# A change to a kernel

A Trainium2 kernel in raw Bass. Each change is traced through the code before it is run; then its result is given, and at the end why.

## The inputs

From the reference program:

~~~python
kernel_name = 'mk_vit_tower_d1_tok_img768_r4_afa6cb'
~~~

The reference program's inputs, by name, type and shape:

~~~text
x: float32 [8, 3, 128, 128]
L0_tok_ln_gamma: float32 [3840]
L0_tok_ln_beta: float32 [3840]
L0_tok_w: float32 [3840, 192]
L0_tok_b: float32 [192]
L0_attn_qkv_w: float32 [576, 192]
L0_attn_qkv_b: float32 [576]
L0_attn_out_w: float32 [192, 192]
L0_attn_out_b: float32 [192]
L0_ffn_router_w: float32 [8, 192]
L0_ffn_w1: float32 [8, 192, 768]
L0_ffn_b1: float32 [8, 768]
L0_ffn_w2: float32 [8, 768, 192]
L0_ffn_b2: float32 [8, 192]
~~~

## The kernel

This version passes the check below. Parts that the changes do not touch are left out, as marked.

~~~python
from contextlib import ExitStack
import concourse.bass as bass
from concourse import mybir
F32 = mybir.dt.float32
F32R = mybir.dt.float32r
U32 = mybir.dt.uint32
ALU = mybir.AluOpType
ACT = mybir.ActivationFunctionType
AX_X = mybir.AxisListType.X
P = 128
PATCH = 16
LN_EPS = 1e-5
HEADS = 12
STRIDE = 8
NEG = -1e30
def vit_tower(nc, x, tok_gamma, tok_beta, tok_w, tok_b, qkv_w, qkv_b, out_w, out_b,
              router_w, w1, b1, w2, b2, out):
    B, C, IMG, _ = x.shape
    D = tok_w.shape[1]
    E, _, F = w1.shape
    GRID = IMG // PATCH
    S = GRID * GRID
    T = B * S
    TT = T // P
    HD = D // HEADS
    NK = S // STRIDE
    SHIFTS = 5
    FEAT = SHIFTS * C * PATCH * PATCH
    QR = PATCH // 2
    REM = D - P
    FC = F // P
    SPAN = 3 * D + D + E
    OUT0, ROUT0 = 3 * D, 4 * D
    WROWS = 96
    HALO = 112
    NX = 8
    LMH = 2 * D + 2
    HIGH0 = D + 2
    STAGE = 2 * F + FC * D
    assert (D, HD, S, T, E, F) == (192, 16, 64, 512, 8, 768)
    with ExitStack() as ctx:
        def sb(name, shape, dt=F32):
            return ctx.enter_context(nc.sbuf_tensor(name, shape, dt))
        def sem(name):
            return ctx.enter_context(nc.semaphore(name))
        ps = ctx.enter_context(nc.psum_tensor("ps", [P, 8, 512], F32))
# ... lines 47 to 125 left out
        qkv = shifted[:, 0:TT * 5 * D].rearrange("p (t n) -> p t n", t=TT)
        kv = qkv[:, :, D:].rearrange("p t (s n) -> p t s n", s=2)
        vbd = shifted[:, TT * 5 * D:TT * 5 * D + B * D].rearrange("p (b n) -> p b n", b=B)
        G, TG = 2, 2 * P
# ... lines 130 to 137 left out
        NS = NK + 2
# ... lines 139 to 150 left out
        NG = 4
# ... lines 152 to 157 left out
        gs = sb("gs", [P, 4, TT])
        gates = sb("gates", [P, TT, E])
        gt = halo[0:E, 0:T].rearrange("e (t p) -> e t p", t=TT)
        lgt = halo[0:E, T:2 * T]
        d_gb, d_halo_w, d_tokb, d_rows, d_small, d_bqk, d_out = (
            sem(n) for n in ("d_gb", "d_halo_w", "d_tokb", "d_rows", "d_small", "d_bqk", "d_out"))
        d_img = [sem(f"d_img{c}") for c in range(C)]
        d_wsh = [[sem(f"d_wsh{half}_{s}") for s in range(SHIFTS)] for half in range(2)]
        d_stage = [sem("d_stage0"), sem("d_stage1")]
        s_prevps, s_prev = sem("s_prevps"), sem("s_prev")
        c_edge, c_pick, c_halo0, c_gath0, c_pool, c_band, c_shiftm, c_ones, c_mask, c_euler = (
            sem(n) for n in ("c_edge", "c_pick", "c_halo0", "c_gath0", "c_pool", "c_band", "c_shiftm", "c_ones",
                             "c_mask", "c_euler"))
        s_gbps, s_gb, s_m, s_gather = (sem(n) for n in ("s_gbps", "s_gb", "s_m", "s_gather"))
        s_tile = [sem(f"s_tile{c}") for c in range(C)]
        s_xt, s_xhi, s_xlo, s_xsq = (sem(n) for n in ("s_xt", "s_xhi", "s_xlo", "s_xsq"))
        s_ht, s_hcopy, s_hedge, s_hhi, s_hlo, s_hsq = (
            sem(n) for n in ("s_ht", "s_hcopy", "s_hedge", "s_hhi", "s_hlo", "s_hsq"))
        s_merge, s_whi, s_wlo = (sem(n) for n in ("s_merge", "s_whi", "s_wlo"))
        s_wdup, s_watps, s_wathi, s_watlo = (sem(n) for n in ("s_wdup", "s_watps", "s_wathi", "s_watlo"))
        s_beta, s_bias, s_emb, s_sumsq, s_meansq = (sem(n) for n in ("s_beta", "s_bias", "s_emb", "s_sumsq", "s_meansq"))
        s_first, s_betapart, s_sqpart = (sem(n) for n in ("s_first", "s_betapart", "s_sqpart"))
        s_stat, s_pow, s_u, s_urow = (sem(n) for n in ("s_stat", "s_pow", "s_u", "s_urow"))
# ... lines 181 to 183 left out
        s_qt, s_qtsb, s_kst, s_ktsb, s_kbd = (sem(n) for n in ("s_qt", "s_qtsb", "s_kst", "s_ktsb", "s_kbd"))
        s_vssb, s_vps, s_vbd = (sem(n) for n in ("s_vssb", "s_vps", "s_vbd"))
        s_tok, s_vtok, s_qk = (sem(n) for n in ("s_tok", "s_vtok", "s_qk"))
        s_prod, s_near, s_sps, s_sc, s_mx, s_sub, s_exp, s_rden = (
            sem(n) for n in ("s_prod", "s_near", "s_sps", "s_sc", "s_mx", "s_sub", "s_exp", "s_rden"))
# ... lines 189 to 196 left out
        s_mm1, s_gelu, s_ghi, s_glo, s_mm2 = (sem(n) for n in ("s_mm1", "s_gelu", "s_ghi", "s_glo", "s_mm2"))
        s_w1hi, s_w2hi, s_w1m, s_w1lo, s_w2lo = (
            sem(n) for n in ("s_w1hi", "s_w2hi", "s_w1m", "s_w1lo", "s_w2lo"))
        s_evl, s_acc, s_dve = (sem(n) for n in ("s_evl", "s_acc", "s_dve"))
        block = ctx.enter_context(nc.Block())
        XB = [1, 2, 3, 4, 5, 6]
        HB = [1, 2, 3, 4]
        WB = [5, 6, 7, 5]
        EMB0, SQB, UB, BETAB = 1, 6, 0, 7
        NTB, QB, KB, VB, SB = (6, 5), 7, 6, (0, 2, 3, 5), (6, 7)
        PREVB = (1, 4)
        PTB, PVB, ATB, OB, N2B = (6, 2), (0, 1), (3, 4), (5, 6), (7, 4)
        RB = 5
        EARLY = 2
        LAG = 3
        HPB = [0, 1, 2, 3]
        GTB = HPB[(2 * FC - LAG - 1) % 4]
        AB = [4, 5, 6, 7]
        WGROUPS = [(0, 0, 4, 0), (1, 0, 4, 0), (0, 4, 4, 384), (1, 4, 4, 384)]
        XGROUPS = 2 * C
        OFF = [0, 1, -1, PATCH, -PATCH]
        def pieces(first, last):
            cut = first + (last - first) // 16 * 16
            return [(first, cut)] + [(cut, last)] * (cut < last)
        def loads_of(half, s):
            lo = half * P + OFF[s]
            return 16 * len(pieces(max(0, lo), min(2 * P, lo + P)))
        def gather_halo(k):
            px = img.rearrange("p c q (w x) -> p w c q x", x=PATCH)
            q_edge = QR - 1 if k == 0 else 0
            nc.vector.tensor_copy(halo_g[:, k, 1:GRID, 0:3 * QR].rearrange("p w (c q) -> p w c q", c=C),
                                  px[:, 0:GRID - 1, :, :, PATCH - 1]).then_inc(s_gather, 1)
            nc.vector.tensor_copy(halo_g[:, k, 0:GRID - 1, 3 * QR:6 * QR].rearrange("p w (c q) -> p w c q", c=C),
                                  px[:, 1:GRID, :, :, 0]).then_inc(s_gather, 1)
            nc.vector.tensor_copy(halo_g[:, k, :, 64:HALO].rearrange("p w (c x) -> p w c x", c=C),
                                  px[:, :, :, q_edge, :]).then_inc(s_gather, 1)
        GATHERS = 3
        def retile(copy_op, c):
            copy_op(tiles[c], img[:, c].rearrange("p q (w x) -> p w q x", x=PATCH)).then_inc(s_tile[c], 1)
        def split_low(pool, e, slot):
            split_low_w1(pool, e, slot)
            split_low_w2(pool, e, slot)
        def split_low_w1(pool, e, slot):
            st, ws = staged[slot], wsplit[slot]
            pool.wait_ge(s_w1hi, e * 2 + 1)
            nc.gpsimd.tensor_tensor(ws[:, W1L:W1L + F], st[:, 0:F], ws[:, W1H:W1H + F].bitcast(F32),
                                    ALU.subtract).then_inc(s_w1m, 1)
            pool.wait_ge(s_w1m, e + 1)
            pool.wait_ge(s_w1hi, e * 2 + 2)
            nc.gpsimd.tensor_tensor(ws[REM:P, W1R:W1R + F], st[REM:P, F:2 * F],
                                    ws[REM:P, W1R:W1R + F].bitcast(F32), ALU.subtract).then_inc(s_w1lo, 1)
            pool.wait_ge(s_w1lo, e + 1)
        def split_low_w2(pool, e, slot):
            st, ws = staged[slot], wsplit[slot]
            pool.wait_ge(s_w1lo, e + 1)
            pool.wait_ge(s_w2hi, e * 2 + 2)
            w2v = ws[:, W2S:].rearrange("p (c n) -> p c n", c=FC)
            nc.gpsimd.tensor_tensor(w2v[:, :, 0:D], st[:, 2 * F:].rearrange("p (c n) -> p c n", c=FC),
                                    w2v[:, :, D:].bitcast(F32), ALU.subtract).then_inc(s_w2lo, 1)
        def copy(o, a):
            return nc.scalar.activation(o, a, ACT.Copy)
        def split_high(slot, part):
            st, ws = staged[slot], wsplit[slot]
            if part < 2:
                to = (W1H, W1R)[part]
                copy(ws[:, to:to + F], st[:, part * F:(part + 1) * F]).then_inc(s_w1hi, 1)
            else:
                c = slice((part - 2) * FC // 2, (part - 1) * FC // 2)
                copy(ws[:, W2S:].rearrange("p (c n) -> p c n", c=FC)[:, c, D:],
                     st[:, 2 * F:].rearrange("p (c n) -> p c n", c=FC)[:, c]).then_inc(s_w2hi, 1)
        def small_dmas(sp):
            def every(ap):
                return ap.unsqueeze(0).broadcast_to([P, ap.shape[0]])
# ... lines 270 to 275 left out
            for n, (o, m) in enumerate(((0, P), (P, REM), (D, P), (D + P, REM))):
                sp.dma_start(bqk[0:m, n:n + 1], qkv_b[o:o + m].unsqueeze(1),
                             allow_slow_non_contiguous=True).then_inc(d_bqk, 16)
            for rows, n, o in ((slice(0, P), 0, 2 * D), (slice(0, REM), 1, 2 * D + P), (slice(REM, P), 1, 2 * D + P)):
                sp.dma_start(bias_v[rows, n:n + 1], qkv_b[o:o + rows.stop - rows.start].unsqueeze(1),
                             allow_slow_non_contiguous=True).then_inc(d_bqk, 16)
            sp.dma_start(b2sb[:], b2).then_inc(d_bqk, 16)
        SMALL_DMAS, BQK_DMAS = 4, 8
        def triple(dst, x_of, w_of, x_stationary):
            order = ((0, 0), (0, 1), (1, 0), (2, 2), (3, 2)) if x_stationary else \
                ((0, 0), (1, 0), (0, 1), (2, 2), (3, 2))
            for n, (a, b) in enumerate(order):
                lhs, rhs = (x_of(a), w_of(b)) if x_stationary else (w_of(b), x_of(a))
                mm = nc.tensor.matmul(dst, lhs, rhs, start=(n == 0), stop=(n == 4))
            return mm
        HALO_W_DMAS = 3 * C
        def load_expert(sp, e, slot):
            st = staged[slot]
            w1e, w2e = w1[bass.ds(e, 1)], w2[bass.ds(e, 1)]
            sp.dma_start(st[:, 0:F], w1e[:, 0:P, :].rearrange("o p f -> (o p) f")).then_inc(d_stage[slot], 16)
            for half in range(2):
                sp.dma_start(st[half * REM:half * REM + REM, F:2 * F],
                             w1e[:, P:D, :].rearrange("o p f -> (o p) f")).then_inc(d_stage[slot], 16)
            sp.dma_start(st[:, 2 * F:].rearrange("p (c n) -> p c n", c=FC),
                         w2e.rearrange("o (c p) n -> (o p) c n", p=P)).then_inc(d_stage[slot], 16)
        STAGE_DMAS = 4
        @block.sync
        def _(sp):
# ... lines 304 to 308 left out
            for half in range(2):
                for s in range(SHIFTS):
                    lo = half * P + OFF[s]
                    first, last = max(0, lo), min(2 * P, lo + P)
                    for a, z in pieces(first, last):
                        sp.dma_start(wsh[a - lo:z - lo, s, half],
                                     wv[a:z, s * C * D:(s + 1) * C * D]).then_inc(d_wsh[half][s], 16)
# ... lines 316 to 321 left out
                above_below = bass.AP(tensor=tok_w.tensor, offset=(3 * C + c) * D,
                                      ap=[[SHIFTS * C * D, PATCH], [last_row * D, 2], [1, D]])
                sp.dma_start(w_halo[64 + PATCH * c:64 + PATCH * (c + 1)], above_below).then_inc(d_halo_w, 16)
            sp.dma_start(tokb_row[:], tok_b.unsqueeze(0)).then_inc(d_tokb, 16)
            small_dmas(sp)
            sp.wait_ge(s_xt, XGROUPS)
            load_expert(sp, 0, 0)
            sp.wait_ge(s_ht, 4)
            load_expert(sp, 1, 1)
            with sp.Fori(1, E // 2) as i:
                for slot in range(2):
                    sp.wait_ge(s_w1lo, i * 2 + slot - 1)
                    sp.wait_ge(s_w2lo, i * 2 + slot - 1)
                    load_expert(sp, i * 2 + slot, slot)
            for t in range(TT):
                sp.wait_ge(s_acc, E * TT + t + 1)
                sp.dma_start(out[t * 2:t * 2 + 2].rearrange("b s d -> (b s) d"),
                             acc[:, t]).then_inc(d_out, 16)
            sp.wait_ge(d_out, 16 * TT)
        @block.gpsimd
        def _(pool):
            nc.gpsimd.memset(gb_nat[:, :, 2, :], 1.0).then_inc(c_ones, 1)
            step = [0]
            def then(ins):
                step[0] += 1
                ins.then_inc(c_pool, 1)
                pool.wait_ge(c_pool, step[0])
# ... lines 349 to 394 left out
                                         group8[:, :].unsqueeze(1).broadcast_to([P, NK, 8]), ALU.mult))
            then(nc.gpsimd.memset(near[:], 0.0))
            then(nc.gpsimd.affine_select(out=near[:], in_=near[:], compare_op=ALU.not_equal, fill=NEG,
                                         base=0, pattern=[[-1, 2], [-8, 16]], channel_multiplier=1))
            then(nc.gpsimd.affine_select(out=near[:, 1], in_=near[:, 1], compare_op=ALU.not_equal, fill=NEG,
                                         base=0, pattern=[[-S, 16]], channel_multiplier=1))
            for e in range(E):
                nc.gpsimd.memset(iota_e[:, e:e + 1], float(e)).then_inc(c_mask, 1)
            pool.wait_ge(s_wlo, 3)
            split_low_w1(pool, 0, 0)
            def rstd(which, g):
                pool.wait_ge(s_ve, which * G + g + 1)
                nc.gpsimd.tensor_tensor(rs[:, which, 2 * g:2 * g + 2], ve[:, which, 2 * g:2 * g + 2],
                                        neg_half[:, 0:2], ALU.pow).then_inc(s_rs, 1)
            pool.wait_ge(c_ones, 3)
            for g in range(G):
                ts = slice(2 * g, 2 * g + 2)
                pool.wait_ge(s_stat, g + 1)
                nc.gpsimd.tensor_tensor(st4[:, 5, ts], st4[:, 4, ts], neg_half[:, ts], ALU.pow).then_inc(s_pow, 1)
# ... lines 414 to 418 left out
            def near_values(g):
                ts = slice(2 * g, 2 * g + 2)
                pool.wait_ge(s_exp, g + 1)
                for s in range(2):
                    nc.gpsimd.tensor_tensor(part_sum[g][:, s].rearrange("p t (g d) -> p t g d", d=HD),
                                            kv[:, ts, s, D:].rearrange("p t (g d) -> p t g d", d=HD),
                                            pr[:, ts, NK + s].unsqueeze(3).broadcast_to([P, 2, HEADS, HD]),
                                            ALU.mult).then_inc(s_nvp, 1)
                pool.wait_ge(s_nvp, 2 * g + 2)
                nc.gpsimd.tensor_tensor(part_sum[g][:, 0], part_sum[g][:, 0], part_sum[g][:, 1],
                                        ALU.add).then_inc(s_nv, 1)
            pool.wait_ge(s_vtok, TT)
            pool.wait_ge(s_prev, TT)
            near_values(0)
            near_values(1)
            pool.wait_ge(s_nv, G)
            pool.wait_ge(s_row, 1)
            pool.wait_ge(s_h, TT)
            pool.wait_ge(s_watps, 4)
            nc.gpsimd.tensor_tensor(hb[:], h[:], const_row[:, :].unsqueeze(1).broadcast_to([P, TT, D]),
                                    ALU.add).then_inc(s_hb, 1)
            split_low_w1(pool, 1, 1)
# ... lines 441 to 450 left out
        def _(act):
# ... lines 452 to 455 left out
            act.wait_ge(d_img[1], 16)
            retile(copy, 1)
            for g in range(XGROUPS):
                c, wh = g // 2, g % 2
# ... lines 460 to 468 left out
            for k in range(2):
                for wh in range(2):
                    act.wait_ge(s_ht, 2 * k + wh + 1)
                    src = ps[:, HB[2 * k + wh], :].rearrange("p (w y h b) -> p h b y w", w=4, b=B, h=2)
                    dst = x_halo[:, k].rearrange("p (b y w) -> p b y w", b=B, y=GRID)[:, :, :, 4 * wh:4 * wh + 4]
                    copy(dst[0:64], src[0:64, k]).then_inc(s_hcopy, 1)
                    to, of = ((1, 0), (0, 1))[k]
                    rows = GRID - 1
                    copy(dst[64:HALO, :, to:to + rows], src[64:HALO, 1 - k, :, of:of + rows]).then_inc(s_hcopy, 1)
            act.wait_ge(s_hcopy, 8)
            act.wait_ge(s_hedge, 2)
            copy(xh[0:HALO, 2 * C:NX], x_halo[0:HALO]).then_inc(s_hhi, 1)
            nc.scalar.activation(sq_halo[0:HALO], x_halo[0:HALO], ACT.Square).then_inc(s_hsq, 1)
            act.wait_ge(d_small, 16 * SMALL_DMAS)
            copy(wraw[:, 0:8, D:], wraw[:, 0:8, P:D]).then_inc(s_wdup, 1)
            copy(wraw[0:E, 8, D:], wraw[0:E, 8, P:D]).then_inc(s_wdup, 1)
            def merged_high(half):
                act.wait_ge(s_merge, C * SHIFTS * (half + 1))
                copy(wlmh[:, half * C:half * C + C, HIGH0:], w_sum[:, half]).then_inc(s_whi, 1)
            def small_high(n):
                rem, _, _, col = WGROUPS[n]
                act.wait_ge(s_watps, n + 1)
                width = 384 if col == 0 else SPAN - 384
                copy(wat[:, 2 if rem else 0, col:col + width], ps[:, WB[n], 0:width]).then_inc(s_wathi, 1)
            merged_high(0)
            act.wait_ge(s_beta, 1)
            copy(beta_part, ps[:, BETAB, 0:D]).then_inc(s_betapart, 1)
            act.wait_ge(s_sumsq, 1)
            copy(sq_part, ps[:, SQB, :]).then_inc(s_sqpart, 1)
            act.wait_ge(s_beta, 2)
            copy(bias_row[:], ps[:, BETAB, 0:D]).then_inc(s_bias, 1)
            nc.scalar.activation(st4[:, 1], ps[:, BETAB, 400:400 + 2 * TT:2], ACT.Copy,
                                 scale=1.0 / FEAT).then_inc(s_meansq, 1)
# ... lines 502 to 506 left out
            act.wait_ge(s_merge, 2 * C * SHIFTS + 2)
            copy(wlmh[0:HALO, 2 * C:NX, HIGH0:], wm_halo[0:HALO]).then_inc(s_whi, 1)
            small_high(2)
            split_high(0, 1)
            act.wait_ge(s_emb, 1)
            copy(u_part[:], ps[:, UB, 0:D]).then_inc(s_u, 1)
            small_high(3)
            copy(b1t[:], ps[:, WB[3], 400:400 + E * FC]).then_inc(s_wathi, 1)
            def high_parts(g, ps_ready, banks, dst, done):
                act.wait_ge(ps_ready, g + 1)
                copy(dst[:, 0:4:2, g * TG:(g + 1) * TG],
                     ps[:, banks[g], :].rearrange("p (k t) -> p k t", k=2)).then_inc(done, 1)
            def transposed_q(g):
                cols = slice(g * TG, (g + 1) * TG)
                act.wait_ge(s_qt, g + 1)
                nc.scalar.activation(qt[:, 0, cols], ps[:, QB, 0:TG], ACT.Identity,
                                     bias=bqk[:, 0:1]).then_inc(s_qtsb, 1)
                nc.scalar.activation(qt[0:REM, 1, cols], ps[0:REM, QB, TG:2 * TG], ACT.Identity,
                                     bias=bqk[0:REM, 1:2]).then_inc(s_qtsb, 1)
            def token_major(t):
                act.wait_ge(s_tok, t + 1)
                copy(kv[:, t, 0, D:], ps[:, 3 * (t % 2) + 2, 0:D]).then_inc(s_vtok, 1)
            def previous(t):
                act.wait_ge(s_prevps, t + 1)
                copy(kv[:, t, 1], ps[:, PREVB[t % 2], 0:2 * D]).then_inc(s_prev, 1)
            def exponentials(g):
                act.wait_ge(s_sub, g + 1)
                nc.scalar.activation(pr[:, 2 * g:2 * g + 2], sc[:, 2 * g:2 * g + 2], ACT.Exp,
                                     scale=float(HD) ** -0.5).then_inc(s_exp, 1)
            def transposed_p(g):
                act.wait_ge(s_ptps, g + 1)
                copy(ptsb[:, g * TG:(g + 1) * TG], ps[0:WROWS, PTB[g], 0:TG]).then_inc(s_pt, 1)
            def last_columns_again(which, g, dst):
                for t in (2 * g, 2 * g + 1):
                    act.wait_ge(s_n, which * TT + t + 1)
                    copy(dst[:, t, D:], dst[:, t, P:D]).then_inc(s_ndup, 1)
            last_columns_again(0, 0, n1)
            high_parts(0, s_nt, NTB, nt, s_nhi)
            split_high(0, 2)
            split_high(0, 3)
            last_columns_again(0, 1, n1)
            act.wait_ge(d_bqk, 16 * BQK_DMAS)
            transposed_q(0)
            high_parts(1, s_nt, NTB, nt, s_nhi)
            token_major(0)
            act.wait_ge(s_kst, 1)
            nc.scalar.activation(kts[:, 0], ps[:, KB, 0:S], ACT.Identity, bias=bqk[:, 2:3]).then_inc(s_ktsb, 1)
            nc.scalar.activation(kts[0:REM, 1], ps[0:REM, KB, S:2 * S], ACT.Identity,
                                 bias=bqk[0:REM, 3:4]).then_inc(s_ktsb, 1)
            copy(v_s[:], ps[0:S, KB, 2 * S:2 * S + D]).then_inc(s_vssb, 1)
            token_major(1)
            transposed_q(1)
            previous(0)
            act.wait_ge(s_emb, G + 1)
            act.wait_ge(d_stage[1], 16 * STAGE_DMAS)
            split_high(1, 0)
            split_high(1, 1)
            token_major(2)
            previous(1)
            token_major(3)
            previous(2)
            split_high(1, 2)
            split_high(1, 3)
            previous(3)
            exponentials(0)
            transposed_p(0)
            exponentials(1)
            transposed_p(1)
            for g in range(G):
                act.wait_ge(s_ao, g + 1)
                copy(ao[:, 2 * g:2 * g + 2, D:], ao[:, 2 * g:2 * g + 2, P:D]).then_inc(s_aodup, 1)
                high_parts(g, s_at, ATB, aot, s_ahi)
            for g in range(G):
# ... lines 580 to 582 left out
            def pair(i, last, first=False):
                for j in range(2 * FC):
# ... lines 585 to 588 left out
                    act.wait_ge(s_gelu, k + 1)
                    copy(g_hi[:, j % NG], gf[:, j % NG]).then_inc(s_ghi, 1)
                    if last and slot == 1 or first and slot == 0:
                        continue
                    if f == 1:
                        act.wait_ge(d_stage[1 - slot], (i + 1 + slot) * (16 * STAGE_DMAS))
                    if 1 <= f <= 4:
                        split_high(1 - slot, f - 1)
            pair(0, False, first=True)
            with act.Fori(1, E // 2 - 1) as i:
                pair(i, False)
            pair(E // 2 - 1, True)
        @block.tensor
        def _(pe):
# ... lines 603 to 605 left out
            pe.wait_ge(c_shiftm, 2)
            def shift(n):
                return band[:, BAND0 + n:BAND0 + n + P]
            dst = ps[:, 0, 0:2 * (SHIFTS - 1) * 9].rearrange("p (h s k) -> p s h k", h=2, s=SHIFTS - 1)
            for s, m in enumerate((from_right[:], from_left[:])):
                nc.tensor.matmul(dst[:, s].rearrange("p h (k c) -> p h k c", c=C), m,
                                 gb_nat[:, :, :, (s + 1) * C:(s + 2) * C], start=True, stop=True)
            for s, half, mats in ((2, 0, ((1, PATCH - P), (0, PATCH))), (2, 1, ((1, PATCH),)),
                                  (3, 0, ((0, -PATCH),)), (3, 1, ((0, P - PATCH), (1, -PATCH)))):
# ... lines 615 to 653 left out
            def rows(ch):
                return slice(0, P if ch < 2 * C else HALO)
            def embed(ch, t):
                tok = slice(t * P, (t + 1) * P)
                nc.tensor.matmul(ps[:, EMB0 + t, 0:LMH], xh[rows(ch), ch, tok], wlmh[rows(ch), ch, :],
                                 start=(ch == 0), stop=False)
                return nc.tensor.matmul(ps[:, EMB0 + t, D:LMH], xl[rows(ch), ch, tok], wlmh[rows(ch), ch, D:],
                                        start=False, stop=(ch == NX - 1))
            def weight_sums(ch):
                return nc.tensor.matmul(ps[:, UB, 0:LMH], ones_r[rows(ch), :], wlmh[rows(ch), ch, :],
                                        start=(ch == 0), stop=(ch == NX - 1))
            n_beta = [0]
            BETAS = 2 * C * SHIFTS + 3
            def beta_product(column, rows_of_w):
                n = n_beta[0]
                n_beta[0] += 1
                tile = slice(n % 4 * 32, n % 4 * 32 + 32)
                return nc.tensor.matmul(ps[tile, BETAB, 0:D], column.broadcast_to([column.shape[0], 32]), rows_of_w,
                                        start=(n < 4), stop=(n >= BETAS - 4))
            def small_transposes(n):
                rem, r0, nr, _ = WGROUPS[n]
                for r in range(nr):
                    mm = nc.tensor.transpose(ps[:, WB[n], r * WROWS:(r + 1) * WROWS],
                                             wraw[:, r0 + r, rem * P:(rem + 1) * P], ident[0:WROWS, 0:WROWS])
                if r0:
                    mm = nc.tensor.transpose(ps[:, WB[n], 384:384 + E], wraw[0:E, 8, rem * P:(rem + 1) * P],
                                             ident[0:E, 0:E])
                if n == 3:
                    mm = nc.tensor.transpose(ps[:, WB[n], 400:400 + E * FC], b1raw[:], ident[0:E * FC, 0:E * FC])
                mm.then_inc(s_watps, 1)
# ... lines 684 to 694 left out
            pe.wait_ge(d_tokb, 16)
            beta_product(ones_f[0:1, 0:1], tokb_row[:]).then_inc(s_beta, 1)
            pe.wait_ge(s_m, 1)
            pe.wait_ge(s_xsq, XGROUPS)
# ... lines 699 to 717 left out
            for t in range(TT):
                mm = nc.tensor.matmul(ps[:, BETAB, 400 + 2 * t:402 + 2 * t], sq_part[:, t * P:(t + 1) * P],
                                      first_rows[:, 0:1].broadcast_to([P, 2]), start=True, stop=True)
            mm.then_inc(s_beta, 1)
            small_transposes(1)
            pe.wait_ge(s_hcopy, 8)
# ... lines 724 to 739 left out
            for g in range(G):
# ... lines 741 to 743 left out
                mm.then_inc(s_emb, 1)
            pe.wait_ge(s_watlo, 1)
            small_transposes(3)
            def transposes(g, src, ready, count, banks, done, again=None):
                for r in range(2):
                    for n in range(2):
                        t = 2 * g + n
                        if r == 0:
                            pe.wait_ge(ready, count(t))
                        elif again:
                            pe.wait_ge(again, count(t))
                        mm = nc.tensor.transpose(ps[:, banks[g], r * TG + n * P:r * TG + (n + 1) * P],
                                                 src[:, t, r * P:(r + 1) * P], ident)
                mm.then_inc(done, 1)
            def nx(cols):
                return lambda a: nt[:, a, cols]
            def wx_(cols):
                return lambda b: wat[:, b, cols]
            def transposed_q(g):
                cols = slice(g * TG, (g + 1) * TG)
                triple(ps[:, QB, 0:TG], nx(cols), wx_(slice(0, P)), False)
                triple(ps[:, QB, TG:2 * TG], nx(cols), wx_(slice(P, 2 * P)), False).then_inc(s_qt, 1)
            def token_major(t):
                b0 = 3 * (t % 2)
                if t >= 2:
                    pe.wait_ge(s_qk, t - 1)
                    pe.wait_ge(s_vtok, t - 1)
                own = slice(t * P, (t + 1) * P)
                triple(ps[:, b0, 0:2 * D], nx(own), wx_(slice(0, 2 * D)), True)
                triple(ps[:, b0 + 2, 0:D], nx(own), wx_(slice(2 * D, 3 * D)), True).then_inc(s_tok, 1)
            def previous_k_v(t):
                pe.wait_ge(s_qk, t + 1)
                pe.wait_ge(s_vtok, t + 1)
                if t >= 2:
                    pe.wait_ge(s_prev, t - 1)
                nc.tensor.matmul(ps[:, PREVB[t % 2], 0:2 * D], shift(-1), kv[:, t, 0], start=True, stop=True)\
                    .then_inc(s_prevps, 1)
            pe.wait_ge(s_watlo, 2)
            transposes(0, n1, s_n, lambda t: t + 1, NTB, s_nt, s_ndup)
            pe.wait_ge(s_watlo, 4)
            pe.wait_ge(s_wathi, 5)
            pe.wait_ge(s_stat, 1)
            pe.wait_ge(s_nhi, 1)
            pe.wait_ge(s_nlo, 1)
            transposed_q(0)
            transposes(1, n1, s_n, lambda t: t + 1, NTB, s_nt, s_ndup)
            pe.wait_ge(s_u, 1)
            pe.wait_ge(s_urow, 1)
# ... lines 792 to 795 left out
            strided = slice(0, T, STRIDE)
            triple(ps[:, KB, 0:S], nx(strided), wx_(slice(D, D + P)), False)
            triple(ps[:, KB, S:2 * S], nx(strided), wx_(slice(D + P, D + 2 * P)), False)
            triple(ps[0:S, KB, 2 * S:2 * S + D], nx(strided), wx_(slice(2 * D, 3 * D)), True).then_inc(s_kst, 1)
            pe.wait_ge(s_h, TT)
            token_major(1)
            pe.wait_ge(s_qtsb, 2)
            transposed_q(1)
            def strided_scores(g):
                pe.wait_ge(s_qtsb, 2 * g + 2)
                pe.wait_ge(s_kbd, 2)
                for b in range(4 * g, 4 * g + 4):
                    tok = slice(b * S, (b + 1) * S)
                    rows = slice(b % 2 * S, (b % 2 + 1) * S)
                    c0 = b // 2 % 2 * HEADS * NK
                    nc.tensor.matmul(ps[rows, SB[g], c0:c0 + 64], qt[:, 0, tok],
                                     kbd_a[:, b].rearrange("p g j -> p (g j)"), start=True, stop=True)
                for b in range(4 * g, 4 * g + 4):
                    tok = slice(b * S, (b + 1) * S)
                    rows = slice(b % 2 * S, (b % 2 + 1) * S)
                    c0 = b // 2 % 2 * HEADS * NK
                    mm = nc.tensor.matmul(ps[rows, SB[g], c0 + 64:c0 + 96], qt[0:REM, 1, tok],
                                          kbd_b[0:REM, b].rearrange("p g j -> p (g j)"), start=True, stop=True)
                mm.then_inc(s_sps, 1)
            def repeated_v(n):
                for b in (2 * n, 2 * n + 1):
                    mm = nc.tensor.matmul(ps[0:WROWS, VB[n], (b % 2) * D:(b % 2 + 1) * D],
                                          key_rep[:, b].rearrange("p j g -> p (j g)"), v_s[:], start=True, stop=True)
                mm.then_inc(s_vps, 1)
            previous_k_v(0)
            pe.wait_ge(s_vssb, 1)
            strided_scores(0)
            token_major(2)
            previous_k_v(1)
            token_major(3)
            previous_k_v(2)
            repeated_v(0)
            repeated_v(1)
            strided_scores(1)
            previous_k_v(3)
            repeated_v(2)
            repeated_v(3)
            pe.wait_ge(d_bqk, 16 * BQK_DMAS)
            pe.wait_ge(s_prev, TT)
            for n, (col, part) in enumerate(((0, 0), (0, 1), (1, 2))):
                mm = nc.tensor.matmul(ps[:, ATB[1], 0:D], bias_v[:, col:col + 1].broadcast_to([P, P]),
                                      wat[:, part, OUT0:OUT0 + D].bitcast(F32), start=(n == 0), stop=(n == 2))
            mm.then_inc(s_vbias, 1)
            for g in range(G):
                pe.wait_ge(s_vbd, 2 * g + 2)
                pe.wait_ge(s_exp, g + 1)
                for n in range(2):
                    mm = nc.tensor.transpose(ps[0:WROWS, PTB[g], n * P:(n + 1) * P],
# ... lines 849 to 851 left out
                for b in range(4 * g, 4 * g + 4):
                    n = b // 2 % 2
                    mm = nc.tensor.matmul(ps[b % 2 * S:(b % 2 + 1) * S, PVB[g], n * D:(n + 1) * D],
                                          ptsb[:, b * S:(b + 1) * S], vbd[0:WROWS, b], start=True, stop=True)
                mm.then_inc(s_pv, 1)
            transposes(0, ao, s_ao, lambda t: t // 2 + 1, ATB, s_at, s_aodup)
            pe.wait_ge(s_row, 1)
            transposes(1, ao, s_ao, lambda t: t // 2 + 1, ATB, s_at, s_aodup)
            for g in range(G):
                pe.wait_ge(s_ahi, g + 1)
                pe.wait_ge(s_alo, g + 1)
                for n in range(2):
                    tok = slice((2 * g + n) * P, (2 * g + n + 1) * P)
                    mm = triple(ps[:, OB[g], n * D:(n + 1) * D], lambda a: aot[:, a, tok],
                                wx_(slice(OUT0, OUT0 + D)), True)
                mm.then_inc(s_op, 1)
            offs = (W1H, W1L, W1R)
            def layer1(i, j):
                ws = wsplit[j // FC]
                c0 = (j % FC) * P
                if j % FC == 0:
                    pe.wait_ge(s_w1m, i * 2 + j // FC + 1)
                    pe.wait_ge(s_w1lo, i * 2 + j // FC + 1)
                triple(ps[:, HPB[j % 4], :], lambda a: n2t[:, a, :],
                       lambda b: ws[:, offs[b] + c0:offs[b] + c0 + P], False).then_inc(s_mm1, 1)
# ... lines 877 to 911 left out
            def gated_biases():
                for t in range(TT):
                    nc.tensor.matmul(ps[:, HPB[t // 2], (t % 2) * D:(t % 2 + 1) * D], gt[:, t], b2sb[:],
                                     start=True, stop=True).then_inc(s_b2, 1)
            def steps(i, last):
                for j in range(2 * FC):
# ... lines 918 to 937 left out
        def _(dve):
            def tt(o, a, b, op):
                return nc.vector.tensor_tensor(o, a, b, op)
# ... lines 941 to 975 left out
                def part(tensor):
                    return tensor[:, c:2 * C:C, :].rearrange("p k (b y w) -> p k b y w", b=B, w=GRID)[
                        :, :, :, :, 4 * wh:4 * wh + 4]
# ... lines 979 to 1016 left out
            def link(ins):
                n_chain[0] += 1
                ins.then_inc(s_dve, 1)
                dve.wait_ge(s_dve, n_chain[0])
# ... lines 1021 to 1023 left out
            def small_low_parts(groups):
                for n in groups:
                    rem, _, _, col = WGROUPS[n]
                    width = 384 if col == 0 else SPAN - 384
                    dve.wait_ge(s_wathi, n + 1 + (n == 3))
                    rows = slice(REM, P) if rem else slice(0, P)
                    tt(wat[rows, 2 if rem else 1, col:col + width], ps[rows, WB[n], 0:width],
                       wat[rows, 2 if rem else 0, col:col + width].bitcast(F32), ALU.subtract).then_inc(s_watlo, 1)
            small_low_parts((0, 1, 2))
            dve.wait_ge(s_emb, 1)
            dve.wait_ge(s_u, 1)
            tt(u_sum[:], ps[:, UB, HIGH0:LMH], u_part[:], ALU.add).then_inc(s_urow, 1)
            def patch_statistics(g):
                ts = slice(2 * g, 2 * g + 2)
                dve.wait_ge(s_emb, g + 2)
                link(nc.vector.tensor_scalar(st4[:, 0, ts].unsqueeze(2), ps[:, EMB0 + 2 * g:EMB0 + 2 * g + 2, D:D + 1],
                                             -1.0 / FEAT, None, ALU.mult))
                dve.wait_ge(s_meansq, 1)
                link(tt(st4[:, 2, ts], st4[:, 0, ts], st4[:, 0, ts], ALU.mult))
                link(tt(st4[:, 3, ts], st4[:, 1, ts], st4[:, 2, ts], ALU.subtract))
                nc.vector.tensor_scalar(st4[:, 4, ts], st4[:, 3, ts], LN_EPS, None, ALU.add).then_inc(s_stat, 1)
            def less_mean(g):
                for t in (2 * g, 2 * g + 1):
                    nc.vector.scalar_tensor_tensor(out=t_a[:, t], in0=u_sum[:], scalar=st4[:, 0, t:t + 1],
                                                   in1=ps[:, EMB0 + t, HIGH0:LMH], op0=ALU.mult,
                                                   op1=ALU.add).then_inc(s_t1, 1)
                for t in (2 * g, 2 * g + 1):
                    dve.wait_ge(s_t1, t + 1)
                    tt(t_a[:, t], t_a[:, t], ps[:, EMB0 + t, 0:D], ALU.add).then_inc(s_t2, 1)
            def embedding(g):
                dve.wait_ge(s_pow, g + 1)
                for t in (2 * g, 2 * g + 1):
                    dve.wait_ge(s_t2, t + 1)
                    nc.vector.scalar_tensor_tensor(out=h[:, t], in0=t_a[:, t], scalar=st4[:, 5, t:t + 1],
                                                   in1=bias_row[:], op0=ALU.mult, op1=ALU.add).then_inc(s_h, 1)
            def statistics(which, g, src, ready, count):
                for t in (2 * g, 2 * g + 1):
                    dve.wait_ge(ready, count(t))
                    nc.vector.bn_stats(bn[:, which, t], src[:, t]).then_inc(s_bn, 1)
                for t in (2 * g, 2 * g + 1):
                    dve.wait_ge(s_bn, which * TT + t + 1)
                    nc.vector.bn_aggr(mv[:, which, t], bn[:, which, t]).then_inc(s_mv, 1)
                dve.wait_ge(s_mv, which * TT + 2 * g + 2)
                nc.vector.tensor_scalar(ve[:, which, 2 * g:2 * g + 2].unsqueeze(2), mv[:, which, 2 * g:2 * g + 2, 1:2],
                                        LN_EPS, None, ALU.add).then_inc(s_ve, 1)
            def normalised(which, g, src, dst):
                dve.wait_ge(s_rs, which * G + g + 1)
                for t in (2 * g, 2 * g + 1):
                    nc.vector.tensor_scalar(dst[:, t, 0:D], src[:, t], mv[:, which, t, 0:1],
                                            rs[:, which, t:t + 1], ALU.subtract, ALU.mult).then_inc(s_n, 1)
            def low_parts(g, hi_ready, banks, dst, done):
                dve.wait_ge(hi_ready, g + 1)
                cols = slice(g * TG, (g + 1) * TG)
                tt(dst[:, 1:4:2, cols], ps[:, banks[g], :].rearrange("p (k t) -> p k t", k=2),
                   dst[:, 0:4:2, cols].bitcast(F32), ALU.subtract).then_inc(done, 1)
# ... lines 1079 to 1088 left out
            embedding(1)
            low_parts(0, s_nhi, NTB, nt, s_nlo)
            statistics(0, 1, h, s_h, lambda t: t + 1)
            normalised(0, 1, h, n1)
            dve.wait_ge(d_rows, 16 * 2)
            low_parts(1, s_nhi, NTB, nt, s_nlo)
            def biased_q_k(t):
                dve.wait_ge(s_tok, t + 1)
                tt(qkv[:, t, 0:2 * D], ps[:, 3 * (t % 2), 0:2 * D], qkvb_row[:, 0:2 * D], ALU.add).then_inc(s_qk, 1)
            def near_scores(t):
                dve.wait_ge(s_qk, t + 1)
                dve.wait_ge(s_prev, t + 1)
                tt(prod[:, t % 2], kv[:, t, :, 0:D], qkv[:, t, 0:D].unsqueeze(1).broadcast_to([P, 2, D]),
                   ALU.mult).then_inc(s_prod, 1)
                dve.wait_ge(s_prod, t + 1)
                nc.vector.tensor_reduce(sc[:, t, NK:],
                                        prod[:, t % 2].rearrange("p s (g d) -> p s g d", d=HD), AX_X,
                                        ALU.add).then_inc(s_near, 1)
            def key_blocks():
                dve.wait_ge(s_ktsb, 2)
                for kbd, m, n, gs_ in ((kbd_a, P, 0, 8), (kbd_b, REM, 1, 4)):
                    tt(kbd[0:m],
                       kts[0:m, n].rearrange("p (b j) -> p b j", b=B).unsqueeze(2).broadcast_to([m, B, gs_, NK]),
                       head_of_row[0:m, 0:gs_].unsqueeze(1).unsqueeze(3).broadcast_to([m, B, gs_, NK]),
                       ALU.mult).then_inc(s_kbd, 1)
            def v_blocks(n):
                dve.wait_ge(s_vps, n + 1)
                tt(vbd[0:WROWS, 2 * n:2 * n + 2].rearrange("p b (g d) -> p b g d", d=HD),
                   ps[0:WROWS, VB[n], 0:2 * D].rearrange("p (b g d) -> p b g d", b=2, d=HD),
                   head_of_key[0:WROWS, :].unsqueeze(1).unsqueeze(3).broadcast_to([WROWS, 2, HEADS, HD]),
                   ALU.mult).then_inc(s_vbd, 1)
            def scores(g):
                ts = slice(2 * g, 2 * g + 2)
                m4 = mask[:, :].unsqueeze(1).unsqueeze(3).broadcast_to([P, 2, NS, HEADS])
                dve.wait_ge(s_sps, g + 1)
                dve.wait_ge(s_near, 2 * g + 2)
                tt(sc[:, ts, 0:NK], ps[:, SB[g], 0:2 * HEADS * NK]
                   .rearrange("p (t g j) -> p t j g", t=2, j=NK), m4[:, :, 0:NK], ALU.add).then_inc(s_sc, 1)
                tt(sc[:, ts, NK:], sc[:, ts, NK:], m4[:, :, NK:], ALU.add).then_inc(s_sc, 1)
# ... lines 1128 to 1133 left out
            def denominators(g):
                ts = slice(2 * g, 2 * g + 2)
                dve.wait_ge(s_exp, g + 1)
                link(nc.vector.tensor_reduce(den[:, ts], pr[:, ts].rearrange("p t s g -> p t g s"), AX_X, ALU.add))
                nc.vector.reciprocal(rden[:, ts], den[:, ts]).then_inc(s_rden, 1)
            def outputs(g):
                ts = slice(2 * g, 2 * g + 2)
                acc_g = part_sum[g]
                dve.wait_ge(s_pv, g + 1)
                dve.wait_ge(s_nv, g + 1)
                tt(acc_g[:, 1], acc_g[:, 0], ps[:, PVB[g], 0:2 * D].rearrange("p (t n) -> p t n", t=2),
                   ALU.add).then_inc(s_pvn, 1)
                dve.wait_ge(s_pvn, g + 1)
                dve.wait_ge(s_rden, g + 1)
                tt(ao[:, ts, 0:D].rearrange("p t (g d) -> p t g d", d=HD),
                   acc_g[:, 1].rearrange("p t (g d) -> p t g d", d=HD),
                   rden[:, ts].unsqueeze(3).broadcast_to([P, 2, HEADS, HD]), ALU.mult).then_inc(s_ao, 1)
# ... lines 1151 to 1173 left out
            def residual(g):
                dve.wait_ge(s_hb, 1)
                dve.wait_ge(s_op, g + 1)
                ts = slice(2 * g, 2 * g + 2)
                tt(h2[:, ts], hb[:, ts], ps[:, OB[g], 0:2 * D].rearrange("p (t n) -> p t n", t=2),
                   ALU.add).then_inc(s_h2, 1)
                statistics(1, g, h2, s_h2, lambda t: t // 2 + 1)
# ... lines 1181 to 1186 left out
            def two_largest():
                dve.wait_ge(s_rt, 1)
                nc.vector.tensor_copy(lg[:, :, :], ps[:, 7, 0:TT * E].rearrange("p (t e) -> p t e", t=TT))\
                    .then_inc(s_acc, TT)
                dve.wait_ge(s_acc, TT)
                for t in range(TT):
                    nc.vector.max(top[:, t], lg[:, t]).then_inc(s_gtop, 1)
                dve.wait_ge(s_gtop, TT)
                tt(gs[:, 0], top[:, :, 1], top[:, :, 0], ALU.subtract).then_inc(s_gsub, 1)
            def their_experts():
                for t in range(TT):
                    nc.vector.max_index(topi[:, t], top[:, t], lg[:, t]).then_inc(s_gidx, 1)
                dve.wait_ge(s_gidx, TT)
                link(nc.vector.tensor_copy(topf[:], topi[:]))
                iota3 = iota_e[:, :].unsqueeze(1).broadcast_to([P, TT, E])
                for n in range(2):
                    link(tt(oh[:, n], iota3, topf[:, :, n:n + 1].broadcast_to([P, TT, E]), ALU.is_equal))
            def gate_values():
                dve.wait_ge(s_gexp, 1)
                link(nc.vector.tensor_scalar(gs[:, 0], gs[:, 1], 1.0, None, ALU.add))
                link(nc.vector.reciprocal(gs[:, 2], gs[:, 0]))
                link(tt(gs[:, 3], gs[:, 1], gs[:, 2], ALU.mult))
                for n in range(2):
                    link(tt(oh[:, n], oh[:, n], gs[:, 2 + n].unsqueeze(2).broadcast_to([P, TT, E]), ALU.mult))
                tt(gates[:], oh[:, 0], oh[:, 1], ALU.add).then_inc(s_gate, 1)
                dve.wait_ge(s_gate, 1)
            def add_biases():
                dve.wait_ge(s_gtps, 1)
                nc.vector.tensor_copy(gt[:], ps[0:E, GTB, :].rearrange("e (t p) -> e t p", t=TT)).then_inc(s_gt, 1)
                for t in range(TT):
                    dve.wait_ge(s_b2, t // 2 * 2 + 2)
                    tt(acc[:, t], acc[:, t], ps[:, HPB[t // 2], (t % 2) * D:(t % 2 + 1) * D],
                       ALU.add).then_inc(s_b2add, 1)
                dve.wait_ge(s_b2add, TT)
            def low_hidden(i, j):
                dve.wait_ge(s_ghi, i * (2 * FC) + j + 1)
                tt(g_lo[:, j % NG], gf[:, j % NG], g_hi[:, j % NG].bitcast(F32), ALU.subtract).then_inc(s_glo, 1)
            def add_expert(e):
                for t0 in range(0, TT, 2):
                    for t in (t0, t0 + 1):
                        dve.wait_ge(s_mm2, e * (FC * TT) + (FC - 1) * TT + t + 1)
                        nc.vector.scalar_tensor_tensor(out=t_a[:, t], in0=ps[:, AB[t], 0:D],
                                                       scalar=gates[:, t, bass.ds(e, 1)], in1=acc[:, t],
                                                       op0=ALU.mult, op1=ALU.add).then_inc(s_evl, 1)
                    for t in (t0, t0 + 1):
                        dve.wait_ge(s_evl, e * TT + t + 1)
                        nc.vector.scalar_tensor_tensor(out=acc[:, t], in0=ps[:, AB[t], D:2 * D],
                                                       scalar=gates[:, t, bass.ds(e, 1)], in1=t_a[:, t],
                                                       op0=ALU.mult, op1=ALU.add).then_inc(s_acc, 1)
            def pair(i, last, first=False):
                for slot in range(2):
                    for j in range(LAG, FC + LAG):
                        if j == FC + LAG - 2:
                            if last and slot == 1:
                                add_biases()
                            add_expert(i * 2 + slot)
                        if not (last and slot == 1 and j >= FC):
                            low_hidden(i, slot * FC + j)
                        if first and slot == 0 and j == LAG:
                            gate_values()
# ... lines 1247 to 1257 left out
_INS = ["x", "L0_tok_ln_gamma", "L0_tok_ln_beta", "L0_tok_w", "L0_tok_b", "L0_attn_qkv_w", "L0_attn_qkv_b",
        "L0_attn_out_w", "L0_attn_out_b", "L0_ffn_router_w", "L0_ffn_w1", "L0_ffn_b1", "L0_ffn_w2", "L0_ffn_b2"]
def kernel(**inputs):
# ... lines 1261 to 1265 left out
    for name in _INS:
        a = np.ascontiguousarray(inputs[name])
        arrays[f"in_{name}"] = a
        args.append(nc.dram_tensor(f"in_{name}", a.shape, mybir.dt.from_np(a.dtype), kind="ExternalInput").ap())
# ... lines 1270 to 1272 left out
    out = nc.dram_tensor("out", (b, s, d), F32, kind="ExternalOutput").ap()
# ... lines 1274 to 1277 left out
~~~

## The check

Each version is built for the chip and then run in the instruction-level simulator with its race detector on. The run must end, and the outputs must be finite and agree with the reference within bounds. A version can fail by a data race, a semaphore race, a deadlock, NaN or inf, wrong values, a read of memory that it has not written, or a refusal by the build. The simulator fills memory that was never written with NaN and refuses most reads of bytes that still belong to an earlier tile. The race detector takes semaphore waits and drains, with what follows from them, as order. Queue order serves between TensorE's matmuls and transposes, except in the row-tile case below; on another engine it does not order a compute instruction's write after an earlier compute instruction's read, whatever the distance. It also counts as data races, when nothing orders them, two engines on one PSUM bank and 32-partition quadrant, reads included; two matmuls from different row tiles of one tiling mode into one bank and quadrant; and two Pool instructions in which different Q7 cores both read or both write the same 16 partitions, the cores being counted from each operand's start partition. A wait on an engine's compute instruction covers its earlier compute instructions. Most reads of SBUF or PSUM bytes last written under another tensor's name are refused, padding included.

## Change 1, to the kernel above

~~~diff
--- before.py
+++ after.py
@@ -164,7 +164,8 @@
         d_img = [sem(f"d_img{c}") for c in range(C)]
         d_wsh = [[sem(f"d_wsh{half}_{s}") for s in range(SHIFTS)] for half in range(2)]
         d_stage = [sem("d_stage0"), sem("d_stage1")]
-        s_prevps, s_prev = sem("s_prevps"), sem("s_prev")
+        s_kvzero = sem("s_kvzero")
+        d_prev = [sem(f"d_prev{t}") for t in range(TT)]
         c_edge, c_pick, c_halo0, c_gath0, c_pool, c_band, c_shiftm, c_ones, c_mask, c_euler = (
             sem(n) for n in ("c_edge", "c_pick", "c_halo0", "c_gath0", "c_pool", "c_band", "c_shiftm", "c_ones",
                              "c_mask", "c_euler"))
@@ -204,7 +205,6 @@
         WB = [5, 6, 7, 5]
         EMB0, SQB, UB, BETAB = 1, 6, 0, 7
         NTB, QB, KB, VB, SB = (6, 5), 7, 6, (0, 2, 3, 5), (6, 7)
-        PREVB = (1, 4)
         PTB, PVB, ATB, OB, N2B = (6, 2), (0, 1), (3, 4), (5, 6), (7, 4)
         RB = 5
         EARLY = 2
@@ -328,6 +328,12 @@
             load_expert(sp, 0, 0)
             sp.wait_ge(s_ht, 4)
             load_expert(sp, 1, 1)
+            sp.wait_ge(s_kvzero, 1)
+            for t in range(TT):
+                sp.wait_ge(s_qk, t + 1)
+                sp.wait_ge(s_vtok, t + 1)
+                for a, z in pieces(1, P):
+                    sp.dma_start(kv[a:z, t, 1], kv[a - 1:z - 1, t, 0]).then_inc(d_prev[t], 16)
             with sp.Fori(1, E // 2) as i:
                 for slot in range(2):
                     sp.wait_ge(s_w1lo, i * 2 + slot - 1)
@@ -401,6 +407,9 @@
             for e in range(E):
                 nc.gpsimd.memset(iota_e[:, e:e + 1], float(e)).then_inc(c_mask, 1)
             pool.wait_ge(s_wlo, 3)
+            pool.wait_ge(s_beta, 1)
+            nc.gpsimd.memset(kv[0:1, :, 1], 0.0).then_inc(s_kvzero, 1)
+            pool.wait_ge(s_kvzero, 1)
             split_low_w1(pool, 0, 0)
             def rstd(which, g):
                 pool.wait_ge(s_ve, which * G + g + 1)
@@ -428,7 +437,8 @@
                 nc.gpsimd.tensor_tensor(part_sum[g][:, 0], part_sum[g][:, 0], part_sum[g][:, 1],
                                         ALU.add).then_inc(s_nv, 1)
             pool.wait_ge(s_vtok, TT)
-            pool.wait_ge(s_prev, TT)
+            for t in range(TT):
+                pool.wait_ge(d_prev[t], 16 * len(pieces(1, P)))
             near_values(0)
             near_values(1)
             pool.wait_ge(s_nv, G)
@@ -526,9 +536,6 @@
             def token_major(t):
                 act.wait_ge(s_tok, t + 1)
                 copy(kv[:, t, 0, D:], ps[:, 3 * (t % 2) + 2, 0:D]).then_inc(s_vtok, 1)
-            def previous(t):
-                act.wait_ge(s_prevps, t + 1)
-                copy(kv[:, t, 1], ps[:, PREVB[t % 2], 0:2 * D]).then_inc(s_prev, 1)
             def exponentials(g):
                 act.wait_ge(s_sub, g + 1)
                 nc.scalar.activation(pr[:, 2 * g:2 * g + 2], sc[:, 2 * g:2 * g + 2], ACT.Exp,
@@ -556,18 +563,14 @@
             copy(v_s[:], ps[0:S, KB, 2 * S:2 * S + D]).then_inc(s_vssb, 1)
             token_major(1)
             transposed_q(1)
-            previous(0)
             act.wait_ge(s_emb, G + 1)
             act.wait_ge(d_stage[1], 16 * STAGE_DMAS)
             split_high(1, 0)
             split_high(1, 1)
             token_major(2)
-            previous(1)
             token_major(3)
-            previous(2)
             split_high(1, 2)
             split_high(1, 3)
-            previous(3)
             exponentials(0)
             transposed_p(0)
             exponentials(1)
@@ -771,14 +774,6 @@
                 own = slice(t * P, (t + 1) * P)
                 triple(ps[:, b0, 0:2 * D], nx(own), wx_(slice(0, 2 * D)), True)
                 triple(ps[:, b0 + 2, 0:D], nx(own), wx_(slice(2 * D, 3 * D)), True).then_inc(s_tok, 1)
-            def previous_k_v(t):
-                pe.wait_ge(s_qk, t + 1)
-                pe.wait_ge(s_vtok, t + 1)
-                if t >= 2:
-                    pe.wait_ge(s_prev, t - 1)
-                nc.tensor.matmul(ps[:, PREVB[t % 2], 0:2 * D], shift(-1), kv[:, t, 0], start=True, stop=True)\
-                    .then_inc(s_prevps, 1)
-            pe.wait_ge(s_watlo, 2)
             transposes(0, n1, s_n, lambda t: t + 1, NTB, s_nt, s_ndup)
             pe.wait_ge(s_watlo, 4)
             pe.wait_ge(s_wathi, 5)
@@ -822,21 +817,16 @@
                     mm = nc.tensor.matmul(ps[0:WROWS, VB[n], (b % 2) * D:(b % 2 + 1) * D],
                                           key_rep[:, b].rearrange("p j g -> p (j g)"), v_s[:], start=True, stop=True)
                 mm.then_inc(s_vps, 1)
-            previous_k_v(0)
             pe.wait_ge(s_vssb, 1)
             strided_scores(0)
             token_major(2)
-            previous_k_v(1)
             token_major(3)
-            previous_k_v(2)
             repeated_v(0)
             repeated_v(1)
             strided_scores(1)
-            previous_k_v(3)
             repeated_v(2)
             repeated_v(3)
             pe.wait_ge(d_bqk, 16 * BQK_DMAS)
-            pe.wait_ge(s_prev, TT)
             for n, (col, part) in enumerate(((0, 0), (0, 1), (1, 2))):
                 mm = nc.tensor.matmul(ps[:, ATB[1], 0:D], bias_v[:, col:col + 1].broadcast_to([P, P]),
                                       wat[:, part, OUT0:OUT0 + D].bitcast(F32), start=(n == 0), stop=(n == 2))
@@ -1097,7 +1087,7 @@
                 tt(qkv[:, t, 0:2 * D], ps[:, 3 * (t % 2), 0:2 * D], qkvb_row[:, 0:2 * D], ALU.add).then_inc(s_qk, 1)
             def near_scores(t):
                 dve.wait_ge(s_qk, t + 1)
-                dve.wait_ge(s_prev, t + 1)
+                dve.wait_ge(d_prev[t], 16 * len(pieces(1, P)))
                 tt(prod[:, t % 2], kv[:, t, :, 0:D], qkv[:, t, 0:D].unsqueeze(1).broadcast_to([P, 2, D]),
                    ALU.mult).then_inc(s_prod, 1)
                 dve.wait_ge(s_prod, t + 1)
~~~

### Trace

1. Hunks in order.
 - Semaphores: `s_prevps` and `s_prev` go; `s_kvzero` and four `d_prev[t]` come.
 - `PREVB = (1, 4)` goes, so banks 1 and 4 lose that use.
 - SP: after `load_expert(sp, 1, 1)`, a wait on `s_kvzero`, then per t waits on `s_qk` and `s_vtok` and copies of `kv[..., t, 0]` into `kv[..., t, 1]`, one partition further on.
 - Pool: a wait on `s_beta`, a memset of `kv[0:1, :, 1]`, and a wait on it.
 - Pool: `s_prev` becomes four `d_prev` waits before `near_values(0)`.
 - ACT: `previous` and its four calls go.
 - PE: `previous_k_v`, its four calls, `pe.wait_ge(s_watlo, 2)` and `pe.wait_ge(s_prev, TT)` go.
 - DVE: `near_scores` waits on `d_prev[t]`.

2. Do the copies cover the right rows? `pieces(1, P)`: cut = 1 + 127 // 16 * 16 = 113, so the pieces are (1, 113) and (113, 128). The copies are kv[1:113] <- kv[0:112] and kv[113:128] <- kv[112:127]. Row p takes row p-1, as `shift(-1)` is used to do, and row 0 is the memset. Each run is 2D = 384 contiguous floats. Source and destination are different column ranges (s=0 and s=1), so they do not overlap. Covered.

3. Are the counts met? Each `d_prev[t]` receives 2 x 16 = 32, and every waiter asks 16 * 2 = 32. The Trainium skill's page on DMA says only the full count means that all data has landed, and warns of two DMAs in flight on one semaphore. Here the only threshold is the total of both, so neither can stand in for the other. No intermediate value is waited on.

4. Is the source complete when a copy is issued? `kv[:, t, 0]` holds K (columns D:2D of `qkv`), written by DVE `biased_q_k(t)` with `s_qk`, and V, written by ACT `token_major(t)` with `s_vtok`. SP waits on `s_qk` and `s_vtok` at t + 1 for each t: t=0 gives 1 and 1, t=2 gives 3 and 3, t=3 gives 4 and 4. The source is ordered.

5. Does the destination still have earlier users? `qkv` is a view of `shifted`, whose earlier use is in lines left out. Pool's memset follows `pool.wait_ge(s_wlo, 3)` and `pool.wait_ge(s_beta, 1)`; the latter covers PE's beta products, which precede that increment on PE. SP's copies follow `s_kvzero` and so inherit both. Printed lines show no other late reader; the definition of `shifted` is unseen, so this rests there.

6. Can the new waits lock up? SP's wait on `s_kvzero` needs `s_wlo` and `s_beta`, neither of which needs an SP item after this place. ACT's `d_stage[1]` wait is met by `load_expert(sp, 1, 1)`, issued earlier. `token_major(t)` on PE needs `s_qk` and `s_vtok` at t - 1 only. The `Fori` loads of experts 2 on come later than before, but attention needs none of them. `near_scores(t)` needs less than it did, since the PE and ACT stages are gone. The DVE call order is in left-out lines. No cycle shows.

7. Now the removed waits. `pe.wait_ge(s_watlo, 2)` stood before `transposes(0, n1, ...)`, which writes bank NTB[0] = 6, also WB[1] = 6. Can it overwrite bank 6 before DVE's `small_low_parts` n=1 reads it? The transposes wait on `s_n`, incremented by DVE's `normalised`, which is defined and called after `small_low_parts((0, 1, 2))` on DVE. A wait on an engine's compute instruction covers its earlier compute instructions, and that DVE read itself waited on `s_wathi` for ACT's read. The removed wait was redundant.

8. `pe.wait_ge(s_prev, TT)` stood before the `bias_v` matmuls into ATB[1] = bank 4. Bank 4 is now last used as EMB0 + 3; DVE's reads of it precede `s_h` = 4, and `pe.wait_ge(s_h, TT)` stands before `token_major(1)`. `token_major` uses banks 0, 2, 3 and 5. Bank 4 is free there.

9. `previous_k_v(t)` also carried `pe.wait_ge(s_qk, t + 1)` and `pe.wait_ge(s_vtok, t + 1)` on the PE queue. Did anything after them rely on those? The next writers are the `repeated_v` calls, with VB = (0, 2, 3, 5). Those are exactly the `token_major` banks: t=0 and t=2 use 0 and 2, t=1 and t=3 use 3 and 5.
 Old order: `token_major(2)`, `previous_k_v(1)`, `token_major(3)`, `previous_k_v(2)` (s_qk >= 3, s_vtok >= 3), `repeated_v(0)` into bank 0, `repeated_v(1)` into bank 2, `strided_scores(1)`, `previous_k_v(3)` (both >= 4), `repeated_v(2)` into bank 3, `repeated_v(3)` into bank 5.
 The waits for 3 and 4 released the banks.

10. New order, with values. `token_major(2)` waits s_qk >= 1, s_vtok >= 1 and writes banks 0 and 2. `token_major(3)` waits s_qk >= 2, s_vtok >= 2 and writes banks 3 and 5. Then `repeated_v(0)` writes `ps[0:WROWS, VB[n], (b % 2) * D:(b % 2 + 1) * D]`, that is partitions 0 to 95 of bank 0, columns 0 to 383. Its body has no wait at all.
 The reader of tile 2 in bank 0 is DVE's `tt(qkv[:, t, 0:2 * D], ps[:, 3 * (t % 2), 0:2 * D], ...)` at t=2, all 128 partitions, columns 0 to 383, after `s_tok` = 3. It increments `s_qk` to 3, and PE never waits for 3 before `repeated_v(0)`.

11. Does another wait close it? Between `token_major(3)` and `repeated_v(0)` nothing remains. Earlier PE waits are `s_vssb` 1 and, in `strided_scores(0)`, `s_qtsb` 2 and `s_kbd` 2. These precede `token_major(2)` itself, so they cannot cover a read that starts only after `s_tok` = 3. Nothing orders the write after the read, whatever DVE's hidden call order is.

12. The others: `repeated_v(1)` overwrites bank 2, read by ACT's `copy(kv[:, t, 0, D:], ...)` at t=2, with no wait for s_vtok >= 3. `strided_scores(1)` waits `s_qtsb` 4 and `s_kbd` 2; ACT's increments of `s_qtsb` come before its `token_major(2)`, so nothing is gained. `repeated_v(2)` and `repeated_v(3)` write banks 3 and 5 without s_qk or s_vtok at 4. All four are open, on the same bank and quadrants, which the PSUM page says the hardware does not arbitrate.

13. Weighing. The copies, counts and memset hold as far as the printed lines go. The fault is the lost bank release in front of `repeated_v`, unordered on every schedule: PE writes bank 0 against DVE's read of it. Wrong K or V values could follow, but the detector would meet the race first. The forecast is a data race on PSUM, first on bank 0 between `repeated_v(0)` and `biased_q_k(2)`, or on bank 2 beside it.

Verdict before the run: it fails with a data race (chance of passing: 3 in 100).

### Result

The version failed with a data race.

~~~text
PsumBankConflict: PSUM bank conflict (core 0): DVE READ(ps) and the earlier PE WRITE(ps) both use PSUM bank 0, partitions 0-31, and nothing orders them: the earlier instruction is PE instruction #290 and engine DVE is only synchronized with PE instructions through #278.
Prior Instruction I-1147 :  PE Matmult out=[dt.float32@ps_set+192:[[4096, 96], [1, 192]]] in=[dt.float32@v_s_set:[[192, 64], [1, 192]], dt.float32@key_rep_set+96:[[768, 64], [1, 96]]] start_tensor_calc=True stop_tensor_calc=True tile_size=(64, 128) tile_position=(0, 0)  update:S[s_vps]++1
Current Instruction I-1947 : DVE TensorTensor wait:S[s_tok]>=3 out=[dt.float32@shifted_set+1920:[[5760, 128], [1, 384]]] in=[dt.float32@ps_set:[[4096, 128], [1, 384]], dt.float32@qkvb_row_set:[[576, 128], [1, 384]]] op=AluOpType.add  update:S[s_qk]++1
~~~

## Trying a fix

Step 10 found this: the earlier PE write (#290, updating `s_vps`) is `repeated_v(0)` into bank 0, and the DVE read waiting for `s_tok` 3 is `biased_q_k(2)`. Step 12's banks 2, 3 and 5 need the same mending, with `s_qk` and `s_vtok` at 3, then 4.

~~~diff
--- before.py
+++ after.py
@@ -822,7 +822,11 @@
             token_major(2)
             token_major(3)
+            pe.wait_ge(s_qk, 3)
+            pe.wait_ge(s_vtok, 3)
             repeated_v(0)
             repeated_v(1)
             strided_scores(1)
+            pe.wait_ge(s_qk, TT)
+            pe.wait_ge(s_vtok, TT)
             repeated_v(2)
             repeated_v(3)
~~~

Waits for 3 release banks 0 and 2, and waits for 4 release banks 3 and 5. They stand where `previous_k_v(2)` and `previous_k_v(3)` made the same waits, so a new deadlock is unlikely. The copies add no need for a later PE step. What remains is a fault the race hid, such as another user of `shifted` in left-out lines or a removed wait that served elsewhere. That risk is small beside the closed fault. Chance of passing: 85 in 100.

The patched version passed the check.

The run confirms that the four waits close the race in the simulator; the patched version was not run on a chip. The patch cures the fault and keeps the DMA copies and the memset. It puts back waits that stood in `previous_k_v(2)` and `previous_k_v(3)`, so PE again cannot start `repeated_v` ahead of those reads. `repeated_v(0)` needs only `s_qk` at 3; `s_vtok` at 3 serves `repeated_v(1)`. No wait was tested alone.

## Why change 1 failed

The deciding rule is the check's own: two engines on one PSUM bank and quadrant need an order, reads included. Before the change, the waits inside `previous_k_v(2)` and `previous_k_v(3)` supplied it. The Trainium skill's PSUM page says the chip does not arbitrate but raises an error, and colliding reads mostly return wrong data, so on a chip the run could end with that error and wrong values where the two accesses overlap (not run).

The trace in hindsight. Steps 9 to 11 decided it, and they hold. Step 12's further conflicts on banks 2, 3 and 5 follow from the printed waits, but the message names bank 0 alone, and the patched version guards all four at once.

One clause of step 6 is false: `near_scores(t)` does not simply need less. It no longer needs the PE and ACT stages, but it now needs SP's copies and, through `s_kvzero`, Pool's memset. Steps 5 and 6 rested partly on left-out lines (earlier users of `shifted`, DVE's call order). The patched version keeps the memset and copies, so the simulator accepts them; a chip run is not shown.

To carry over. When a block is removed from an engine's queue, its waits go with it. List the semaphore values that they reached, and check whether later instructions on that queue, or work ordered through them, reuse memory that those waits had released or read data that they had covered, with no other wait for it.
